# A change to a kernel

A Trainium2 kernel in raw Bass. Each change is traced through the code before it is run; then its result is given, and at the end why.

## The inputs

From the reference program:

~~~python
kernel_name = 'mk_flamingo_gated_d1_seqx_r8_8b3bd0'
~~~

The reference program's inputs, by name, type and shape:

~~~text
x: float32 [2, 256, 256]
ctx_512: float32 [2, 512, 64]
g_xattn: float32 [1]
g_ffn: float32 [1]
L0_xattn_Wq: float32 [256, 256]
L0_xattn_Wkv_expand: float32 [512, 64]
L0_xattn_Wout: float32 [256, 256]
L0_ffn_router_weight: float32 [64, 256]
L0_ffn_gate_up_proj: float32 [64, 256, 192]
L0_ffn_down_proj: float32 [64, 96, 256]
~~~

## The kernel

This version passes the check below. Parts that the changes do not touch are left out, as marked.

~~~python
from contextlib import ExitStack
import concourse.bass as bass
from concourse import mybir
ALU = mybir.AluOpType
ACT = mybir.ActivationFunctionType
AX = mybir.AxisListType
F32 = mybir.dt.float32
BF16 = mybir.dt.bfloat16
F16 = mybir.dt.float16
F32R = mybir.dt.float32r
U32 = mybir.dt.uint32
P = 128
B, S, H = 2, 256, 256
NH, HD, L = 16, 16, 64
E, I, TOPK, CAP = 64, 96, 8, 128
TILES = B * S // P
QT = S // P
# ... lines 18 to 20 left out
QUADS = B * NH // 4
# ... lines 22 to 24 left out
WORK = 4352
# ... lines 26 to 28 left out
XE_SEMS = 8
# ... lines 30 to 32 left out
NO_TOKEN = TILES * P
NO_ROW = EARLY * CAP
CHUNK = 4
ROUTES = ((0, 1), (2,), (3,))
ROWS = GATHERED * TOPK
RANKS = TILES * TOPK
SINGLES = 9
FIRST_FOUND = 5
FAR = 1024
MAGIC = float(3 << 22)
NOT_CHOSEN = -1e30
# ... lines 44 to 48 left out
def flamingo_moe(nc, x, ctx_kv, g_xattn, g_ffn, wq, wkv, wout, router, gate_up, down, out):
    with ExitStack() as stack:
        def sb(name, shape, dt=F32):
            return stack.enter_context(nc.sbuf_tensor(name, shape, dt))
        def sem(name):
            return stack.enter_context(nc.semaphore(name))
        scores = stack.enter_context(nc.psum_tensor("scores", [P, 4, 512], F32))
        bank = [scores[:, j, :] for j in range(4)]
        bank += [stack.enter_context(nc.psum_tensor(f"bank{i}", [P, 512], F32)) for i in range(4, 8)]
        xn2_dram = nc.dram_tensor("xn2_dram", (TILES * P + 1, XW), F32, kind="Internal").ap()
        ye_dram = nc.dram_tensor("ye_dram", (EARLY * CAP + 1, H), F32, kind="Internal").ap()
        gate_w = sb("gate_w", [P, E, KC * 2 * I])
        down_all = sb("down_all", [P, E, H])
        x_sb = sb("x_sb", [P, TILES, H])
        xn = sb("xn", [P, TILES, H])
# ... lines 64 to 74 left out
        gates = sb("gates", [P, 2])
        parity = sb("parity", [P, 2])
        minus_one = sb("minus_one", [P, 2])
# ... lines 78 to 83 stand in the diff
        logvar = sb("logvar", [P, TILES])
        rstd = sb("rstd", [P, TILES])
        negtop = sb("negtop", [P, TILES])
        rmean = sb("rmean", [P, 1])
        sum8 = sb("sum8", [P, TILES])
        exp8 = sb("exp8", [P, TILES, TOPK])
        share = sb("share", [P, TILES])
        place1 = sb("place1", [P, TILES, E])
        slot_token = sb("slot_token", [P, E], U32)
        row8 = sb("row8", [P, ROWS], U32)
# ... lines 94 to 97 left out
        y_high = [sb(f"y_high{b}", [P, H], F32R) for b in range(2)]
        y_low = [sb(f"y_low{b}", [P, H], F32R) for b in range(2)]
        work = sb("work", [P, WORK])
        def carver(tensor, words):
            used = [0]
            def take(n, dt=F32, parts=P):
                a = tensor[0:parts, used[0]:used[0] + n]
                used[0] += n
                assert used[0] <= words
                return a if dt == F32 else a.bitcast(dt)
            return take
# ... lines 109 to 111 left out
        take = carver(reserved, reserved_words)
# ... lines 113 to 122 left out
        take = carver(reserved, reserved_words)
        take(reserved_words - RANK_CHUNKS * CHUNK * KC * 2 * I)
        rank_expert = take(RANKS * E // 2, F16).rearrange("p (r e) -> p r e", e=E)
        rank_place = [take(TOPK * CAP // 2, F16).rearrange("p (k s) -> p k s", s=CAP) for _ in range(TILES)]
        take = carver(xe[:].rearrange("p r n -> p (r n)"), XE_RING * XW)
        wq_sb = take(KC * H).rearrange("p (o i) -> p o i", o=KC)
        wout_sb = take(KC * H).rearrange("p (o i) -> p o i", o=KC)
        tops = take(2 * QT * P).rearrange("p (y t c) -> p y t c", y=2, t=QT)
        take = carver(work, WORK)
        woT = take(GROUPS * H).rearrange("p (g n) -> p g n", g=GROUPS)
        attT = take(GROUPS * S).rearrange("p (g t) -> p g t", g=GROUPS)
        rden = take(S)
        x1T = take(QT * KC * P).rearrange("p (t k n) -> p t k n", t=QT, k=KC)
        router_sb = take(H, parts=E)
        shifted = [take(S) for _ in range(2)]
        take = carver(work, WORK)
        onehot = [take(TILES * P // 2, F16).rearrange("p (t s) -> p t s", t=TILES) for _ in range(2)]
        y_sb = [take(H) for _ in range(Y_RING)]
# ... lines 141 to 145 left out
        rp = take(TILES * E).rearrange("p (t e) -> p t e", t=TILES)
        rp2 = take(TILES * E).rearrange("p (t e) -> p t e", t=TILES)
        far = take(TILES * E).rearrange("p (t e) -> p t e", t=TILES)
        rselb = take(TILES * E // 2, BF16).rearrange("p (t e) -> p t e", t=TILES)
        top = take(RANKS).rearrange("p (t k) -> p t k", t=TILES)
        far8 = take(RANKS)
# ... lines 152 to 157 stand in the diff
        def xe_of(e):
            if e < XE_RING:
                return xe[:, e, :], 0
            if e < XE_SEMS:
                at = (e - XE_RING) * XW
                return xn[:].rearrange("p t h -> p (t h)")[:, at:at + XW], 0
            at = (e - XE_SEMS) * XW
            return used_gates[:, at:at + XW], used_up(at + XW)
        def weight_of(e):
            return xe_of(e)[0][:, H + e:H + e + 1]
        def row_of(c):
# ... lines 169 to 175 stand in the diff
        gate_w_in, down_w_in = sem("gate_w_in"), sem("down_w_in")
        gate_w_late_in = [sem(f"gate_w_late_in{c}") for c in range((E - RESERVED) // CHUNK)]
        ident_built, eps_built, consts, warm_built = sem("ident_built"), sem("eps_built"), sem("consts"), sem("warm_built")
        parity_built, v_zeroed, k_act, k_dve = sem("parity_built"), sem("v_zeroed"), sem("k_act"), sem("k_dve")
        wkv_turned, ctx_turned, wq_turned, router_turned, wout_turned, xn_turned = (
            sem(n) for n in ("wkv_turned", "ctx_turned", "wq_turned", "router_turned", "wout_turned", "xn_turned"))
        wqT_done, wkvT_done, ctxT_done, woT_done, rT_done = (
            sem(n) for n in ("wqT_done", "wkvT_done", "ctxT_done", "woT_done", "rT_done"))
        xn_done, xnT_act, xnT_dve = sem("xn_done"), sem("xnT_act"), sem("xnT_dve")
        var_done, log_done, rstd_done = sem("var_done"), sem("log_done"), sem("rstd_done")
        k_mm, v_mm, v_done = sem("k_mm"), sem("v_mm"), sem("v_done")
        q_mm, q_act, q_dve = sem("q_mm"), sem("q_act"), sem("q_dve")
        scored, topped, tops_turned, shifted_done = (sem(n) for n in ("scored", "topped", "tops_turned", "shifted_done"))
        scored_again, exped, causal, pv_done = (sem(n) for n in ("scored_again", "exped", "causal", "pv_done"))
        router_centred = sem("router_centred")
        den_logged, rden_done = sem("den_logged"), sem("rden_done")
# ... lines 192 to 197 stand in the diff
        onehot_done, slots_mm, slots_done, rows_ready = (
            sem(n) for n in ("onehot_done", "slots_mm", "slots_done", "rows_ready"))
        places_known, distances, ranked_act, ranked_done, ranked_mm, all_slots = (
            sem(n) for n in ("places_known", "distances", "ranked_act", "ranked_done", "ranked_mm", "all_slots"))
        xe_in = [sem(f"xe_in{i}") for i in range(XE_SEMS)]
        xe_turned, xeT_done, gu_mm, silu_done, hid_done, hid_turned, hT_done, y_mm, y_done = (
            sem(n) for n in ("xe_turned", "xeT_done", "gu_mm", "silu_done", "hid_done", "hid_turned",
                             "hT_done", "y_mm", "y_done"))
        y_out = [sem(f"y_out{i}") for i in range(Y_RING)]
        y_high_done, y_low_done, scatter_done, scattered = (
            sem(n) for n in ("y_high_done", "y_low_done", "scatter_done", "scattered"))
        zero_built, zero_stored = sem("zero_built"), sem("zero_stored")
        row_in = [sem(f"row_in{c}") for c in range(ROWS)]
        shared_done, out_act, out_dve, stored = sem("shared_done"), sem("out_act"), sem("out_dve"), sem("stored")
        dve_step = sem("dve_step")
# ... lines 213 to 217 left out
        def turned_tops_in(i):
            return bank[4 if i == 0 else 7 if i < QUADS - 1 else 0]
# ... lines 220 to 225 left out
            return (bank[7], bank[7], bank[2])[n]
        def turned_in(n):
            return (bank[7], bank[3], bank[4])[n]
# ... lines 229 to 235 stand in the diff
            return spread_in(e) + 2
        def halves(b):
            return b[:].rearrange("p (g t) -> p g t", g=GROUPS)
        block = stack.enter_context(nc.Block())
        @block.sync
        def _(sp):
            def load_x(b):
                sp.dma_start(x_sb[:, QT * b:QT * b + QT, :], x_tiles[:, QT * b:QT * b + QT, :]).then_inc(x_in[b], 16)
            load_x(0)
            sp.dma_start(wq_sb, wq.rearrange("(o p) i -> p o i", p=P)).then_inc(wq_in, 16)
            load_x(1)
            sp.dma_start(wout_sb, wout.rearrange("(o p) i -> p o i", p=P)).then_inc(wout_in, 16)
            sp.dma_start(router_sb, router).then_inc(router_in, 16)
            sp.wait_ge(x_in[0], 16)
            sp.wait_ge(wkv_in, 16)
            sp.wait_ge(ctx_in, 32)
            sp.wait_ge(wq_in, 16)
            sp.wait_ge(x_in[1], 16)
            def load_gate(e, n, signal):
                sp.dma_start(gate_w[:, e:e + n, :].rearrange("p e (c f) -> p e c f", c=KC),
                             gate_up[e:e + n].rearrange("e (c p) f -> p e c f", c=KC)).then_inc(signal, 16)
            for e in range(0, E, CHUNK):
                if e < RESERVED:
                    load_gate(e, CHUNK, gate_w_in)
                sp.dma_start(down_w[:, e:e + CHUNK, :],
                             down[e:e + CHUNK].rearrange("e i h -> i e h")).then_inc(down_w_in, 16)
            sp.wait_ge(zero_built, 1)
# ... lines 263 to 275 stand in the diff
            for e in range(EARLY):
                sp.wait_ge(y_done, e + 1)
                sp.dma_start(ye_dram[e * CAP:e * CAP + CAP, :], y_sb[e % Y_RING]).then_inc(y_out[e % Y_RING], 16)
                late = RESERVED + e - LATE_FROM
                if RESERVED <= late < E:
                    if late == E - RANK_CHUNKS * CHUNK:
                        sp.wait_ge(all_slots, 1)
                    load_gate(late, 1, gate_w_late_in[(late - RESERVED) // CHUNK])
            sp.wait_ge(out_act, 1)
            sp.dma_start(out_tiles[:, 0, :], xn[:, 0, :]).then_inc(stored, 16)
            sp.wait_ge(out_dve, 1)
            sp.dma_start(out_tiles[:, SHARED, :], xn[:, SHARED, :]).then_inc(stored, 16)
            sp.wait_ge(stored, 16 * TILES)
        @block.gpsimd
        def _(pool):
# ... lines 291 to 315 left out
            def count_up(out, pattern, base, per_partition):
                const(pool.iota(out, pattern=pattern, base=base, channel_multiplier=per_partition,
                                allow_small_or_imprecise_dtypes=True))
# ... lines 319 to 324 stand in the diff
            pool.wait_ge(consts, n_consts[0])
            pool.memset(zero_row, 0.0).then_inc(zero_built, 1)
            pool.wait_ge(zero_built, 1)
# ... lines 328 to 334 stand in the diff
            for i in range(QUADS):
                causal_probs(i)
            last_token, last_row = pool.to_reg(NO_TOKEN), pool.to_reg(NO_ROW)
            for t in ROUTES[0]:
# ... lines 339 to 344 stand in the diff
                rows, free_after = xe_of(e)
                if e < SINGLES:
                    pool.wait_ge(slots_done, e + 1)
# ... lines 348 to 351 left out
                if e >= SINGLES:
                    pool.wait_ge(gu_mm, max(free_after, e - LEAD - (e - SINGLES) // GAIN))
                pool.indirect_dma_start(
                    out=rows, out_offset=None, in_=xn2_dram,
                    in_offset=bass.IndirectOffsetOnAxis(ap=slot_token[:, e:e + 1], axis=0),
                    bounds_check=last_token, oob_is_err=False).then_inc(xe_in[e % XE_SEMS], 16)
# ... lines 358 to 360 left out
            for c in range(ROWS):
                rows, free_after = row_of(c)
                pool.wait_ge(gu_mm, max(free_after, min(E, ROWS_FROM + 2 * c // 3)))
                pool.indirect_dma_start(
                    out=rows, out_offset=None, in_=ye_dram,
                    in_offset=bass.IndirectOffsetOnAxis(ap=row8[:, c:c + 1], axis=0),
                    bounds_check=last_row, oob_is_err=False).then_inc(row_in[c], 16)
        @block.tensor
        def _(pe):
# ... lines 370 to 374 left out
            def stay_warm(b, times):
                for _ in range(times):
                    nc.tensor.matmul(b[:], warm[:], warm[:].unsqueeze(1).broadcast_to([P, 4, P]), start=True, stop=True)
# ... lines 378 to 390 left out
            def turn_xn(b, k, into):
                turn_blocks([(xn[:, QT * b + t, k * P:k * P + P], into[:, t * P:t * P + P]) for t in range(QT)], xn_turned)
            def score(i):
# ... lines 394 to 399 left out
                for qt, cols in enumerate((slice(0, P), slice(P, 3 * P))):
                    for j in range(4):
                        rows, at = slice(HP * j, HP * j + HP), b * S
# ... lines 403 to 407 left out
            def turn_tops(i):
                pe.wait_ge(topped, 2 * i + 2)
                turn_blocks([(tops[:, i % 2, t, :], turned_tops_in(i)[:, t * P:t * P + P]) for t in range(QT)], tops_turned)
            def score_again(i, p):
                b, g, y = quad_of(i)
                pe.wait_ge(shifted_done, i + 1)
                if i or p:
                    pe.wait_ge(exped, 4 * i + 2 * p)
                for kt, cols in enumerate((slice(0, 2 * P), slice(2 * P, 3 * P))):
                    for j in (2 * p, 2 * p + 1):
                        rows, at = slice(HP * j, HP * j + HP), b * S
                        last = nc.tensor.matmul(bank[4 + j % 2][:, cols], kT[rows, y, g, at + kt * P:at + kt * P + P],
                                                shifted[i % 2][rows, kt * P:S], start=(kt == 0), stop=True,
                                                skip_group_check=True)
                        if kt:
# ... lines 423 to 432 stand in the diff
                        last = nc.tensor.matmul(bank[6][HP * j:HP * j + HP, den * S + kt * P:den * S + S], weights,
                                                probT[i % 2][:, j, kt * 2 * P:2 * P + kt * P],
                                                start=(y == 0 and kt == 0 and den == 0),
                                                stop=(y == 1 and kt == 1), skip_group_check=True)
                if kt:
                    last.then_inc(pv_done, 1)
            def project(n):
                pe.wait_ge(attT_done, GROUPS * (1 if n == 0 else B))
                for c, t in enumerate(ROUTES[n]):
                    for g in range(GROUPS):
                        last = nc.tensor.matmul(projected_in(n)[:, c * H:c * H + H], attT[:, g, t % QT * P:t % QT * P + P],
                                                woT[:, g, :], start=(g == 0), stop=(g == GROUPS - 1))
                last.then_inc(projected, 1)
            def turn_x1(n):
                pe.wait_ge(x1_done, n + 1)
                turn_blocks([(x_sb[:, t, k * P:k * P + P], turned_in(n)[:, (c * KC + k) * P:(c * KC + k + 1) * P])
                             for c, t in enumerate(ROUTES[n]) for k in range(KC)], x1_turned)
            def logits(n):
                pe.wait_ge(x1T_done, n + 1)
                for t in ROUTES[n]:
                    for k in range(KC):
                        last = nc.tensor.matmul(logits_of(t), x1T[:, t % QT, k, :], rT[:, k, :],
                                                start=(k == 0), stop=(k == KC - 1))
                last.then_inc(logits_done, 1)
            def count(n):
                pe.wait_ge(selected, n + 1)
                for c, t in enumerate(ROUTES[n]):
                    for q in range(t + 1):
                        last = nc.tensor.matmul(counts_of(n)[:, c, :], earlier[:] if q == t else ones[:],
                                                rselb[:, q, :], start=(q == 0), stop=(q == t))
                last.then_inc(counted, 1)
# ... lines 464 to 477 left out
            pe.wait_ge(xn_done, QT)
# ... lines 479 to 494 left out
            for i in range(QUADS):
# ... lines 496 to 523 left out
                if i == 0:
# ... lines 525 to 531 left out
                    stay_warm(bank[6], 4)
                elif i == 1:
                    for g in range(GROUPS):
                        queries(g, 1, bank[7][:, g * S:g * S + S])
                elif i == 2:
                    values_in(1, bank[7])
                elif i == 3:
# ... lines 539 to 541 left out
                elif i == 4:
# ... lines 543 to 545 left out
                elif i == 5:
                    project(0)
                elif i == 6:
                    turn_x1(0)
                elif i == 7:
                    stay_warm(bank[3], 3)
                    count(0)
                if i:
                    attend(i - 1, 0)
                score_again(i, 1)
                if i:
# ... lines 557 to 579 stand in the diff
                pe.wait_ge(onehot_done, e + 1)
                if e:
                    pe.wait_ge(slots_done, e)
                for t in range(TILES):
                    last = nc.tensor.matmul(bank[0][:, 0:1], onehot[e % 2][:, t, :], ids16[:, t:t + 1],
                                            start=(t == 0), stop=(t == TILES - 1))
                last.then_inc(slots_mm, 1)
            def find_ranked(t):
                if t == 0:
                    pe.wait_ge(ranked_act, 1)
                else:
                    pe.wait_ge(ranked_done, t)
# ... lines 592 to 598 stand in the diff
                if e:
                    pe.wait_ge(xeT_done, e)
                rows = xe_of(e)[0][:, 0:H].rearrange("s (c p) -> s c p", c=KC)
# ... lines 602 to 614 left out
            def scatter_of(e):
# ... lines 616 to 618 left out
                for t in range(SHARED if e < EARLY else TILES):
                    first = t >= SHARED and e == EARLY
                    for part in (0, 1):
                        last = nc.tensor.matmul(bank[6 + t // 2][:, t % 2 * H:t % 2 * H + H],
                                                scatter[e % 2][:, t * P:t * P + P], (y_high, y_low)[part][e % 2][:],
                                                start=(first and t % 2 == 0 and part == 0),
                                                stop=(e == E - 1 and part == 1), skip_group_check=True)
                    if e == E - 1 and t == SHARED - 1:
                        last.then_inc(shared_done, 1)
# ... lines 628 to 636 stand in the diff
                pe.wait_ge(hid_done, e + 1)
# ... lines 638 to 647 stand in the diff
                if 0 <= s < E:
# ... lines 649 to 658 stand in the diff
                            pe.wait_ge(all_slots, 1)
                        scatter_of(e)
                if 0 <= s - 2 < E:
# ... lines 662 to 667 stand in the diff
        def _(act):
            copy = nc.scalar.copy
            act.dma_start(wkv_sb, wkv.rearrange("(p r) l -> p r l", r=4)).then_inc(wkv_in, 16)
            for b in range(B):
                act.dma_start(ctx_sb[:, QT * b:QT * b + QT, :],
                              ctx_kv[b, 0:S, :].rearrange("(p t) l -> p t l", t=QT)).then_inc(ctx_in, 16)
            nc.scalar.preload_act_table_set("natural_log_exp_and_others")
            def spread(n, tiles):
                act.wait_ge(eps_built, 1)
                act.wait_ge(var_done, n + 1)
                nc.scalar.activation(logvar[:, tiles], mv[:, tiles, 1], ACT.Ln, bias=eps[:]).then_inc(log_done, 1)
                act.wait_ge(log_done, n + 1)
                nc.scalar.activation(rstd[:, tiles], logvar[:, tiles], ACT.Exp, scale=-0.5).then_inc(rstd_done, 1)
            def keys(y, b):
                nc.scalar.activation(kT[:, y, :, b * S:b * S + S], halves(bank[5 + b]), ACT.Identity,
                                     bias=minus_one[:, y:y + 1], scale=parity[:, y:y + 1]).then_inc(k_act, 1)
            def keep_values(b, a):
                v_in = a[:].rearrange("p (t h d) -> p t h d", t=QT, d=HD)
                for y in range(2):
                    copy(v_sb[:, QT * b:QT * b + QT, y::2, y * HD:y * HD + HD], v_in[:, :, y::2, :]).then_inc(v_done, 1)
            def queries(y, b, into, a):
                nc.scalar.activation(into, a, ACT.Copy, scale=parity[:, y:y + 1]).then_inc(q_act, 1)
# ... lines 690 to 693 left out
            spread(0, slice(0, QT))
            act.wait_ge(wq_turned, 1)
            nc.scalar.activation(wqT.rearrange("p k n -> p (k n)"), bank[4][:], ACT.Copy,
                                 scale=float(HD) ** -0.5).then_inc(wqT_done, 1)
# ... lines 698 to 702 left out
            spread(1, slice(QT, TILES))
# ... lines 704 to 712 left out
            def exps(i, p):
                if i >= 2 and p == 0:
                    act.wait_ge(pv_done, i - 1)
                for j in (2 * p, 2 * p + 1):
                    act.wait_ge(scored_again, 4 * i + j + 1)
                    nc.scalar.activation(probT[i % 2][:, j, :], bank[4 + j % 2][:, 0:3 * P], ACT.Exp).then_inc(exped, 1)
            def invert_sums(pair):
                act.wait_ge(pv_done, 2 * pair + 2)
                if pair:
                    act.wait_ge(attT_done, pair)
                nc.scalar.activation(rden, bank[6][:, S:2 * S], ACT.Ln).then_inc(den_logged, 1)
                act.wait_ge(den_logged, pair + 1)
                nc.scalar.activation(rden, rden, ACT.Exp, scale=-1.0).then_inc(rden_done, 1)
            def keep_x1T(n):
                act.wait_ge(x1_turned, n + 1)
                tiles = slice(0, QT) if n == 0 else slice(n - 1, n)
                wide = len(ROUTES[n]) * KC * P
                copy(x1T[:, tiles].rearrange("p t k n -> p (t k n)"), turned_in(n)[:, 0:wide]).then_inc(x1T_done, 1)
            def exp_logits(n):
# ... lines 732 to 738 stand in the diff
            for i in range(QUADS):
                if i >= 3 and i % 2:
                    invert_sums(i // 2 - 1)
                if i == 6:
                    spread(2, slice(0, QT))
# ... lines 744 to 747 left out
                elif i == 1:
# ... lines 749 to 751 left out
                elif i == 2:
                    act.wait_ge(v_mm, 2)
                    keep_values(1, bank[7])
                elif i == 3:
# ... lines 756 to 758 left out
                    nc.scalar.activation(tgates[:], gates[:], ACT.Exp, scale=2.0).then_inc(gates_exped, 1)
                elif i == 4:
                    act.wait_ge(router_turned, 1)
                    copy(rT[:].rearrange("p k n -> p (k n)"), bank[7][:, 0:KC * E]).then_inc(rT_done, 1)
                elif i == 6:
                    keep_x1T(0)
# ... lines 765 to 784 stand in the diff
                    act.wait_ge(xe_turned, e + 1)
                    if e >= 2:
                        act.wait_ge(gu_mm, e - 1)
                    copy(xeT[e % 2].rearrange("p k t -> p (k t)"), bank[1][:, 0:KC * P]).then_inc(xeT_done, 1)
                if 0 <= s < E:
# ... lines 790 to 793 left out
                    nc.scalar.activation(sil[e % 2], bank[3 + e % 2][:, 0:I], ACT.Silu).then_inc(silu_done, 1)
                if 0 <= s - 2 < E:
# ... lines 796 to 800 left out
                    nc.scalar.activation(y_sb[e % Y_RING], y_bank(e)[:, 0:H], ACT.Copy,
                                         scale=weight_of(e)).then_inc(y_done, 1)
# ... lines 803 to 809 left out
            for t in range(SHARED):
                copy(xn[:, t, :], bank[6][:, t * H:t * H + H]).then_inc(out_act, 1)
            act.wait_ge(out_act, 2)
            act.dma_start(out_tiles[:, 1, :], xn[:, 1, :]).then_inc(stored, 16)
            act.wait_ge(out_dve, 2)
            act.dma_start(out_tiles[:, SHARED + 1, :], xn[:, SHARED + 1, :]).then_inc(stored, 16)
        @block.vector
        def _(dve):
            v = nc.vector
            steps = [0]
            def then(ins):
                steps[0] += 1
                ins.then_inc(dve_step, 1)
                dve.wait_ge(dve_step, steps[0])
# ... lines 824 to 837 left out
            def moments(tiles):
                for t in tiles:
                    last = v.bn_stats(stats[:, t, :], x_sb[:, t, :])
                then(last)
                for t in tiles:
                    last = v.bn_aggr(mv[:, t, :], stats[:, t, :])
                last.then_inc(var_done, 1)
            def normalise(n, tiles, signal):
                dve.wait_ge(rstd_done, n + 1)
                for t in tiles:
                    v.tensor_scalar(xn[:, t, :], x_sb[:, t, :], mv[:, t, 0:1], rstd[:, t:t + 1],
                                    ALU.subtract, ALU.mult).then_inc(signal, 1)
# ... lines 850 to 864 left out
            def normalise_values(pair):
# ... lines 866 to 868 left out
                v.tensor_tensor(attT[:, pair % GROUPS, :], bank[6][:, 0:S], rden, ALU.mult).then_inc(attT_done, 1)
# ... lines 870 to 877 left out
            def queries(g, a):
                v.tensor_scalar(qT[:, 0, g, 0:S], a, parity[:, 0:1], None, ALU.mult).then_inc(q_dve, 1)
            def keys(y, b):
                v.tensor_scalar(kT[:, y, :, b * S:b * S + S], halves(bank[5 + b]), parity[:, y:y + 1],
                                minus_one[:, y:y + 1], ALU.mult, ALU.add).then_inc(k_dve, 1)
# ... lines 883 to 886 left out
            normalise(1, range(QT, TILES), xn_done)
# ... lines 888 to 890 left out
            def open_gates():
                dve.wait_ge(gates_exped, 1)
                then(v.tensor_scalar(tgates[:], tgates[:], 1.0, None, ALU.add))
                then(v.reciprocal(tgates[:], tgates[:]))
                v.tensor_scalar(tgates[:], tgates[:], -2.0, 1.0, ALU.mult, ALU.add).then_inc(tanh_done, 1)
            def centre_router():
                dve.wait_ge(router_in, 16)
                then(v.tensor_reduce(rmean[0:E], router_sb, AX.X, ALU.add))
                then(v.tensor_scalar(rmean[0:E], rmean[0:E], 1.0 / H, None, ALU.mult))
                v.tensor_scalar(router_sb, router_sb, rmean[0:E], None, ALU.subtract).then_inc(router_centred, 1)
            def residual(n):
                dve.wait_ge(tanh_done, 1)
                dve.wait_ge(projected, n + 1)
                for c, t in enumerate(ROUTES[n]):
# ... lines 905 to 913 stand in the diff
                for t in ROUTES[n]:
                    last = v.max(top[:, t, :], logits_of(t))
                then(last)
# ... lines 917 to 932 stand in the diff
                tiles = tiles_of(n)
                dve.wait_ge(selected, n + 1)
                then(v.tensor_tensor(far[:, tiles, :], rselb[:, tiles, :],
                                     expert_far[:].unsqueeze(1).broadcast_to([P, len(ROUTES[n]), E]), ALU.mult))
            def place(n):
                tiles = tiles_of(n)
                dve.wait_ge(counted, n + 1)
                v.scalar_tensor_tensor(out=place1[:, tiles, :], in0=counts_of(n), scalar=1.0, in1=rselb[:, tiles, :],
                                       op0=ALU.add, op1=ALU.mult).then_inc(placed, 1)
            def rank_experts(b):
                tiles, ranks = slice(QT * b, QT * b + QT), slice(QT * b * TOPK, QT * (b + 1) * TOPK)
                dve.wait_ge(placed, 1 if b == 0 else len(ROUTES))
                then(v.tensor_tensor(far[:, tiles, :], far[:, tiles, :], place1[:, tiles, :], ALU.subtract))
                for t in range(QT * b, QT * b + QT):
                    last = v.max(far8[:, t * TOPK:t * TOPK + TOPK], far[:, t, :])
                then(last)
                then(v.tensor_scalar(up8[:, ranks], far8[:, ranks], 1.0 / FAR, 0.2495, ALU.mult, ALU.add))
                then(v.tensor_scalar(up8[:, ranks], up8[:, ranks], MAGIC, -MAGIC, ALU.add, ALU.add))
                v.scalar_tensor_tensor(out=place8[:, ranks], in0=up8[:, ranks], scalar=float(FAR),
                                       in1=far8[:, ranks], op0=ALU.mult, op1=ALU.subtract).then_inc(places_known, 1)
                dve.wait_ge(places_known, b + 1)
            def mark_experts(b, part):
                t = QT * b + part
                ranks = slice(t * TOPK, t * TOPK + TOPK)
                then(v.tensor_tensor(rank_expert[:, ranks, :], expert_up[:].unsqueeze(1).broadcast_to([P, TOPK, E]),
                                     up8[:, ranks].unsqueeze(2).broadcast_to([P, TOPK, E]), ALU.is_equal))
                then(v.tensor_scalar(rank_expert[:, ranks, :], rank_expert[:, ranks, :], ids[:, t:t + 1], None, ALU.mult))
# ... lines 960 to 963 left out
            def read_ranked():
                dve.wait_ge(ranked_mm, TILES)
                v.tensor_scalar(slot_token[:, SINGLES:E], bank[7][:, TILES * E + SINGLES:TILES * E + E],
                                float(NO_TOKEN), None, ALU.add).then_inc(all_slots, 1)
            def find_rows():
                up, place_in = up8[:, SHARED * TOPK:RANKS], place8[:, SHARED * TOPK:RANKS]
                past, row = past8[:, 0:ROWS], far8[:, SHARED * TOPK:RANKS]
                v.tensor_scalar(past, place_in, float(CAP), float(NO_ROW), ALU.is_gt, ALU.mult)
                then(v.scalar_tensor_tensor(out=row, in0=up, scalar=-float(CAP), in1=place_in, op0=ALU.mult, op1=ALU.add))
                then(v.scalar_tensor_tensor(out=row, in0=row, scalar=float(E * CAP - 1), in1=past,
                                            op0=ALU.add, op1=ALU.max))
                v.tensor_scalar(row8[:], row, float(NO_ROW), None, ALU.min).then_inc(rows_ready, 1)
            def add_row(c):
                t = SHARED + c // TOPK
                dve.wait_ge(row_in[c], 16)
                then(v.tensor_tensor(x_sb[:, t, :], x_sb[:, t, :], row_of(c)[0], ALU.add))
            for i in range(QUADS):
# ... lines 981 to 984 left out
                if i == 6:
                    normalise(2, ROUTES[0], xn2_done)
                if i >= 3 and i % 2:
                    normalise_values(i // 2 - 1)
                if i + 1 < QUADS:
                    find_tops(i + 1)
                if i == 2:
                    centre_router()
                if i == 4:
# ... lines 994 to 1022 stand in the diff
                for t in range(TILES):
                    last = v.tensor_scalar(onehot[e % 2][:, t, :], slot1[:], place1[:, t, e:e + 1], None, ALU.is_equal)
                last.then_inc(onehot_done, 1)
            def read_slots(e):
                dve.wait_ge(slots_mm, e + 1)
                v.tensor_scalar(slot_token[:, e:e + 1], bank[0][:, 0:1], float(NO_TOKEN), None,
                                ALU.add).then_inc(slots_done, 1)
            dve.wait_ge(placed, len(ROUTES))
            def hide(e):
                dve.wait_ge(silu_done, e + 1)
                if e >= 2:
                    dve.wait_ge(hid_turned, e - 1)
                v.tensor_tensor(hid[e % 2], sil[e % 2], bank[3 + e % 2][:, I:2 * I], ALU.mult).then_inc(hid_done, 1)
            for e in range(FIRST_FOUND):
# ... lines 1037 to 1065 stand in the diff
                elif s == 20:
                    find_rows()
                for e in range(E):
# ... lines 1069 to 1075 left out
                    dve.wait_ge(y_done, e + 1)
                    v.tensor_copy(y_high[e % 2][:], y_sb[e % Y_RING]).then_inc(y_high_done, 1)
                    dve.wait_ge(y_high_done, e + 1)
                    v.tensor_tensor(y_low[e % 2][:], y_sb[e % Y_RING], y_high[e % 2][:].bitcast(F32),
                                    ALU.subtract).then_inc(y_low_done, 1)
# ... lines 1081 to 1084 left out
            for t in range(SHARED, TILES):
                v.tensor_tensor(xn[:, t, :], bank[6 + t // 2][:, t % 2 * H:t % 2 * H + H], x_sb[:, t, :],
# ... lines 1087 to 1089 left out
_OUTS = [((B, S, H), 'float32')]
# ... lines 1091 to 1108 left out
~~~

## The check

Each version is built for the chip and then run in the instruction-level simulator with its race detector on. The run must end, and the outputs must be finite and agree with the reference within bounds. A version can fail by a data race, a semaphore race, a deadlock, NaN or inf, wrong values, a read of memory that it has not written, or a refusal by the build. The simulator fills memory that was never written with NaN and refuses most reads of bytes that still belong to an earlier tile.

## Change 1, to the kernel above

~~~diff
--- before.py
+++ after.py
@@ -78,6 +78,7 @@
         warm = sb("warm", [P, P], BF16)
         tgates = sb("tgates", [P, 2])
         eps = sb("eps", [P, 1])
+        first_token = sb("first_token", [P, 1], U32)
         one = sb("one", [P, 1])
         stats = sb("stats", [P, TILES, 6])
         mv = sb("mv", [P, TILES, 2])
@@ -152,6 +153,9 @@
         up8 = take(RANKS)
         place8 = take(RANKS)
         past8 = take(RANKS)
+        take = carver(work, WORK)
+        take(2048)
+        unread = take(H)
         used_gates = gate_w[:].rearrange("p e n -> p (e n)")
         def used_up(word):
             return (word - 1) // (KC * 2 * I) + 1
@@ -169,7 +173,7 @@
             at = (E - XE_SEMS) * XW + c * H
             return used_gates[:, at:at + H], used_up(at + H)
         def y_bank(e):
-            return bank[0 if e % 2 else 2]
+            return bank[0 if e % 2 and e > 2 else 2]
         x_in = [sem(f"x_in{b}") for b in range(B)]
         wq_in, ctx_in, wkv_in, wout_in, router_in, gates_in = (
             sem(n) for n in ("wq_in", "ctx_in", "wkv_in", "wout_in", "router_in", "gates_in"))
@@ -192,6 +196,8 @@
         attT_done, projected, x1_done = (sem(n) for n in ("attT_done", "projected", "x1_done"))
         gates_exped, tanh_done = sem("gates_exped"), sem("tanh_done")
         xn2_done, xn2_stored, xn2_first_stored = sem("xn2_done"), sem("xn2_stored"), sem("xn2_first_stored")
+        unread_in, xn2_pool, weighted_pool = sem("unread_in"), sem("xn2_pool"), sem("weighted_pool")
+        summed, share_done = sem("summed"), sem("share_done")
         x1_turned, x1T_done, logits_done = sem("x1_turned"), sem("x1T_done"), sem("logits_done")
         top_done, logits_exped, selected, counted, placed, weighted = (
             sem(n) for n in ("top_done", "logits_exped", "selected", "counted", "placed", "weighted"))
@@ -229,7 +235,7 @@
         def tiles_of(n):
             return slice(ROUTES[n][0], ROUTES[n][-1] + 1)
         def found_in(s):
-            return {0: (5,), 1: (6,), 2: (7, 8)}.get(s, ())
+            return (FIRST_FOUND + s - 1,) if 1 <= s <= SINGLES - FIRST_FOUND else ()
         def spread_in(e):
             return e + (4 if e < 8 else 3 if e < 16 else 2)
         def scattered_in(e):
@@ -263,13 +269,16 @@
             sp.dma_start(xn2_dram[NO_TOKEN:NO_TOKEN + 1, :], zero_row).then_inc(zero_stored, 16)
             sp.dma_start(ye_dram[NO_ROW:NO_ROW + 1, :], zero_row[:, 0:H]).then_inc(zero_stored, 16)
             def store_weights(n):
-                sp.wait_ge(weighted, n + 1)
+                if n == 0:
+                    sp.wait_ge(weighted, 1)
+                else:
+                    sp.wait_ge(weighted_pool, n)
                 tiles = tiles_of(n)
                 sp.dma_start(xn2_dram[tiles.start * P:tiles.stop * P, H:XW].rearrange("(t p) e -> p t e", p=P),
                              rp[:, tiles, :]).then_inc(xn2_stored, 16)
             store_weights(0)
             for t in range(QT, TILES):
-                sp.wait_ge(xn2_done, t + 1)
+                sp.wait_ge(xn2_pool, t - QT + 1)
                 sp.dma_start(xn2_dram[t * P:t * P + P, 0:H], xn[:, t, :]).then_inc(xn2_stored, 16)
             store_weights(1)
             store_weights(2)
@@ -319,6 +328,7 @@
             count_up(slot1[:], [[1, P]], 1, 0)
             count_up(ids[:], [[P, TILES]], -NO_TOKEN, 1)
             count_up(ids16[:], [[P, TILES]], -NO_TOKEN, 1)
+            count_up(first_token[:], [[0, 1]], 0, 0)
             count_up(tokens[:], [[1, TILES * P]], 0, 0)
             count_up(expert_up[:], [[-1, E]], E, 0)
             count_up(expert_far[:], [[-FAR, E]], E * FAR, 0)
@@ -328,7 +338,7 @@
             def causal_probs(i):
                 for p in range(2):
                     pool.wait_ge(exped, 4 * i + 2 * p + 2)
-                    for c in (0, 2):
+                    for c in (2, 0) if p == 0 else (0, 2):
                         part = probT[i % 2][:, 2 * p:2 * p + 2, c * P:c * P + P]
                         pool.affine_select(out=part, in_=part, compare_op=ALU.is_ge, fill=0.0, base=0,
                                            pattern=[[0, 2], [1, P]], channel_multiplier=-1).then_inc(causal, 1)
@@ -339,6 +349,20 @@
                 pool.wait_ge(xn2_done, t + 1)
                 pool.dma_start(xn2_dram[t * P:t * P + P, 0:H], xn[:, t, :]).then_inc(xn2_first_stored, 16)
             pool.wait_ge(zero_stored, 32)
+            pool.indirect_dma_start(
+                out=unread, out_offset=None, in_=x.rearrange("b s h -> (b s) h"),
+                in_offset=bass.IndirectOffsetOnAxis(ap=first_token[:], axis=0),
+                bounds_check=last_token, oob_is_err=False).then_inc(unread_in, 16)
+            pool.wait_ge(rstd_done, 4)
+            for t in range(QT, TILES):
+                pool.tensor_scalar(xn[:, t, :], x_sb[:, t, :], mv[:, t, 0:1], rstd[:, t:t + 1],
+                                   ALU.subtract, ALU.mult).then_inc(xn2_pool, 1)
+            pool.wait_ge(share_done, 1)
+            for t in range(QT, TILES):
+                pool.wait_ge(logits_exped, t + 1)
+                pool.tensor_scalar(rp[:, t, :], rp[:, t, :], share[:, t:t + 1], tgates[:, 1:2],
+                                   ALU.mult, ALU.mult).then_inc(weighted_pool, 1)
+            pool.wait_ge(unread_in, 16)
             pool.wait_ge(xn2_first_stored, 16 * QT)
             pool.wait_ge(xn2_stored, 16 * (QT + len(ROUTES)))
             for e in range(E):
@@ -423,10 +447,9 @@
                             last.then_inc(scored_again, 1)
             def attend(i, kt):
                 b, g, y = quad_of(i)
-                if kt == 0:
-                    pe.wait_ge(causal, 4 * i + 4)
-                    if y == 0 and i:
-                        pe.wait_ge(attT_done, i // 2)
+                pe.wait_ge(causal, 4 * i + 3 + kt)
+                if kt == 0 and y == 0 and i:
+                    pe.wait_ge(attT_done, i // 2)
                 for den in (0, 1):
                     for j in range(4):
                         weights = ones_of[:, y, :] if den else v_sb[:, QT * b + kt, 8 * g + 2 * j + y, :]
@@ -557,23 +580,24 @@
                     attend(i - 1, 1)
                 if i == 6:
                     logits(0)
-            stay_warm(bank[3], 8)
+            stay_warm(bank[3], 4)
             attend(QUADS - 1, 0)
             attend(QUADS - 1, 1)
             stay_warm(bank[3], 6)
             project(1)
             project(2)
-            pe.wait_ge(exped, 4 * QUADS)
-            stay_warm(bank[5], 6)
             turn_x1(1)
+            stay_warm(bank[1], 2)
+            turn_x1(2)
             logits(1)
-            turn_x1(2)
+            stay_warm(bank[1], 2)
             logits(2)
-            for n in (1, 2):
-                count(n)
+            stay_warm(bank[1], 3)
+            count(1)
             for t in range(SHARED):
                 nc.tensor.matmul(bank[6][:, t * H:t * H + H], ident[:], x_sb[:, t, :], start=(t == 0), stop=False,
                                  skip_group_check=True)
+            count(2)
             pe.wait_ge(gate_w_in, 16 * (RESERVED // CHUNK))
             pe.wait_ge(down_w_in, 16 * (E // CHUNK))
             def find_slots(e):
@@ -592,7 +616,7 @@
                 for k in range(TOPK):
                     r = t * TOPK + k
                     last = nc.tensor.matmul(bank[7][:, TILES * E:TILES * E + E], rank_place[t][:, k, :],
-                                            rank_expert[:, r, :], start=(r == 0), stop=(r == RANKS - 1))
+                                            rank_expert[:, r, :], start=(t == 1 and k == 0), stop=(r == RANKS - 1))
                 last.then_inc(ranked_mm, 1)
             def turn_rows(e):
                 pe.wait_ge(xe_in[e % XE_SEMS], 16 * (e // XE_SEMS) + 16)
@@ -628,9 +652,11 @@
                 last.then_inc(scattered, 1)
             def down_of(e):
                 pe.wait_ge(hT_done, e + 1)
-                if e >= 2:
+                if e >= 3:
                     pe.wait_ge(y_done, e - 1)
-                elif e == 1:
+                elif e:
+                    pe.wait_ge(y_done, e)
+                if e == 3:
                     pe.wait_ge(slots_done, SINGLES)
                 nc.tensor.matmul(y_bank(e)[:, 0:H], hT[e % 2], down_w[:, e, :], start=True, stop=True).then_inc(y_mm, 1)
             def turn_hidden(e):
@@ -638,10 +664,13 @@
                 if e:
                     pe.wait_ge(hT_done, e)
                 nc.tensor.transpose(bank[5][0:I, 0:P], hid[e % 2], ident[:]).then_inc(hid_turned, 1)
-            stay_warm(bank[0], 5)
+            find_ranked(1)
+            stay_warm(bank[1], 2)
             for e in range(FIRST_FOUND):
                 find_slots(e)
-                stay_warm(bank[4], 2)
+                if e + 1 < FIRST_FOUND:
+                    stay_warm(bank[4], 2)
+            find_ranked(0)
             for s in range(-1, E + 4):
                 if s + 1 < E and s:
                     turn_rows(s + 1)
@@ -649,10 +678,6 @@
                     gate_up_of(s)
                 if s == 0:
                     turn_rows(s + 1)
-                for e in found_in(s):
-                    find_slots(e)
-                if s in (1, 3, 4, 5):
-                    find_ranked((1, 3, 4, 5).index(s))
                 for e in range(E):
                     if scattered_in(e) == s and s < E:
                         if e == EARLY:
@@ -662,6 +687,10 @@
                     down_of(s - 2)
                 if 0 <= s - 1 < E:
                     turn_hidden(s - 1)
+                for e in found_in(s):
+                    find_slots(e)
+                if s in (4, 5):
+                    find_ranked(s - 2)
                 if s >= E:
                     scatter_of(s - 4)
         @block.scalar
@@ -732,7 +761,7 @@
                 act.wait_ge(top_done, n + 1)
                 for t in ROUTES[n]:
                     nc.scalar.activation(exp8[:, t, :], top[:, t, :], ACT.Exp, bias=negtop[:, t:t + 1],
-                                         scale=rstd[:, t:t + 1], accum_out=sum8[:, t:t + 1])
+                                         scale=rstd[:, t:t + 1], accum_out=sum8[:, t:t + 1]).then_inc(summed, 1)
                 for t in ROUTES[n]:
                     nc.scalar.activation(rp[:, t, :], logits_of(t), ACT.Exp, bias=negtop[:, t:t + 1],
                                          scale=rstd[:, t:t + 1]).then_inc(logits_exped, 1)
@@ -765,20 +794,20 @@
                 elif i == 7:
                     exp_logits(0)
                 exps(i, 1)
+            invert_sums(QUADS // 2 - 1)
+            for n in (1, 2):
+                keep_x1T(n)
+            spread(3, slice(QT, TILES))
+            for n in (1, 2):
+                exp_logits(n)
+            nc.scalar.preload_act_table(ACT.Silu)
             act.wait_ge(places_known, 1)
             act.wait_ge(consts, n_consts[0])
             for k in range(TOPK):
                 nc.scalar.activation(rank_place[0][:, k, :], slot1[:], ACT.Abs, bias=place8[:, k:k + 1],
                                      scale=-1.0).then_inc(distances, 1)
-            invert_sums(QUADS // 2 - 1)
             act.wait_ge(distances, TOPK)
             nc.scalar.activation(rank_place[0], rank_place[0], ACT.Relu, bias=one[:], scale=-1.0).then_inc(ranked_act, 1)
-            for n in (1, 2):
-                keep_x1T(n)
-                spread(2 + n, tiles_of(n))
-            for n in (1, 2):
-                exp_logits(n)
-            nc.scalar.preload_act_table(ACT.Silu)
             for s in range(-1, E + 3):
                 if s + 1 < E:
                     e = s + 1
@@ -905,9 +934,9 @@
                     last = v.scalar_tensor_tensor(out=x_sb[:, t, :], in0=projected_in(n)[:, c * H:c * H + H],
                                                   scalar=tgates[:, 0:1], in1=x_sb[:, t, :], op0=ALU.mult, op1=ALU.add)
                 last.then_inc(x1_done, 1)
-            def spread_of(n):
+            def spread_of(n, tiles):
                 dve.wait_ge(x1_done, n + 1)
-                moments(ROUTES[n])
+                moments(tiles)
             def choose(n):
                 dve.wait_ge(logits_done, n + 1)
                 tiles = tiles_of(n)
@@ -917,16 +946,15 @@
                 for t in ROUTES[n]:
                     last = v.match_replace(rp2[:, t, :], top[:, t, :], logits_of(t), NOT_CHOSEN)
                 then(last)
-                v.tensor_scalar(rselb[:, tiles, :], rp2[:, tiles, :], NOT_CHOSEN, None, ALU.is_le).then_inc(selected, 1)
-                dve.wait_ge(rstd_done, n + 3)
+                dve.wait_ge(rstd_done, min(n, 1) + 3)
                 for t in ROUTES[n]:
                     last = v.tensor_scalar(negtop[:, t:t + 1], top[:, t, 0:1], rstd[:, t:t + 1], -1.0, ALU.mult, ALU.mult)
                 last.then_inc(top_done, 1)
-            def weigh(n):
-                tiles = tiles_of(n)
-                dve.wait_ge(logits_exped, tiles.stop)
-                then(v.reciprocal(share[:, tiles], sum8[:, tiles]))
-                for t in ROUTES[n]:
+                v.tensor_scalar(rselb[:, tiles, :], rp2[:, tiles, :], NOT_CHOSEN, None, ALU.is_le).then_inc(selected, 1)
+            def weigh():
+                dve.wait_ge(logits_exped, QT)
+                then(v.reciprocal(share[:, 0:QT], sum8[:, 0:QT]))
+                for t in ROUTES[0]:
                     last = v.tensor_scalar(rp[:, t, :], rp[:, t, :], share[:, t:t + 1], tgates[:, 1:2], ALU.mult, ALU.mult)
                 last.then_inc(weighted, 1)
             def count_far(n):
@@ -994,29 +1022,27 @@
                     open_gates()
                 if i == 5:
                     residual(0)
-                    spread_of(0)
+                    spread_of(0, ROUTES[0])
                 if i == 7:
                     dve.wait_ge(consts, n_consts[0])
                     choose(0)
                     count_far(0)
                     place(0)
-                    weigh(0)
+                    weigh()
                     rank_experts(0)
                     mark_experts(0, 0)
                     mark_experts(0, 1)
             normalise_values(QUADS // 2 - 1)
             mark_places(1)
             residual(1)
-            spread_of(1)
             residual(2)
+            spread_of(2, range(QT, TILES))
             choose(1)
-            spread_of(2)
-            normalise(3, ROUTES[1], xn2_done)
             choose(2)
-            normalise(4, ROUTES[2], xn2_done)
-            for n in (1, 2):
-                place(n)
-                weigh(n)
+            place(1)
+            dve.wait_ge(summed, TILES)
+            v.reciprocal(share[:, QT:TILES], sum8[:, QT:TILES]).then_inc(share_done, 1)
+            place(2)
             def mark_slots(e):
                 if e >= 2:
                     dve.wait_ge(slots_mm, e - 1)
@@ -1037,29 +1063,29 @@
                 mark_slots(e)
                 if e != 1:
                     read_slots(max(e - 1, 0))
+            read_slots(FIRST_FOUND - 1)
             for n in (1, 2):
                 count_far(n)
             rank_experts(1)
-            read_slots(FIRST_FOUND - 1)
             for s in range(E + 3):
                 if s < E:
                     hide(s)
                 if s == 0:
                     mark_slots(5)
                     mark_slots(6)
+                elif s == 1:
                     read_slots(5)
-                elif s == 1:
+                    mark_slots(7)
+                    mark_experts(1, 0)
+                elif s == 2:
                     read_slots(6)
-                    mark_slots(7)
                     mark_slots(8)
-                elif s == 2:
+                    mark_experts(1, 1)
+                elif s == 3:
                     read_slots(7)
-                    read_slots(8)
-                    mark_experts(1, 0)
-                elif s == 3:
-                    mark_experts(1, 1)
                     mark_places(2)
                 elif s == 4:
+                    read_slots(8)
                     mark_places(3)
                 elif s == 5:
                     read_ranked()
~~~

### Trace

1. The diff in order.
 - New `first_token`; `unread` at `work[2048:2304]`; `y_bank(1)` moves from bank 0 to bank 2.
 - New semaphores `unread_in`, `xn2_pool`, `weighted_pool`, `summed`, `share_done`; `found_in` becomes one expert per s, 1..4.
 - SP store waits are retargeted to the Pool semaphores.
 - Pool: an extra iota, mask order changed, a dummy gather, and normalisation and weighting of tiles 2 and 3.
 - PE: finer `causal` wait, tail reordered, a wait on `exped` removed, `find_ranked` order 1, 0, 2, 3, new `down_of` waits.
 - ACT: `summed` increments, rank placement of tile 0 after `exp_logits`, one joint `spread(3, ...)`.
 - DVE: `top_done` before `selected`, one `moments` for tiles 2 and 3, `weigh` for tiles 0 and 1 only, slot marking rescheduled.

2. Does `causal` at 4i+3 cover the masks of kt=0? The increments for quad i are (p0,c2)=1, (p0,c0)=2, (p1,c0)=3, (p1,c2)=4. kt=0 reads columns 0:256, which need both c=0 masks, present at 3. kt=1 reads 256:384 and waits for 4. Pool's wait before p=1 is `exped` 4i+4, so the unmasked part is complete too. Closed.

3. Is the removed `pe.wait_ge(exped, 4 * QUADS)` still needed for bank 4 in `turn_x1(2)`? `attend(7, 1)` waits `causal` 32, and Pool reached that only after `exped` 32. Banks 4 and 5 have been read. Closed.

4. Who owns `work[2048:2304]`? With GROUPS=2 the first carving is woT 0:512, attT to 1024, rden to 1280, x1T to 1792, router to 2048, then `shifted[0]` 2048:2304 and `shifted[1]` 2304:2560. The last reader of `shifted[0]` is `score_again(6)`. Pool has passed `exped` 32 in `causal_probs(7)`, which needs the scores of quad 7, later on PE. The DMA therefore follows the reader.
 Could rp, rp2, far and the others lie there? They are contiguous, and `choose(0)` and `exp_logits(0)` write them in quad 7 beside x1T and `shifted[1]`, so a block starting at 2048 would already collide with `shifted[1]`. Their exact base is left out. Expert-loop buffers there are written only after row gathers, and Pool waits `unread_in` 16 before the first gather. Closed as far as printed.

5. Is the dummy gather legal? `first_token` is iota [[0,1]], base 0: index 0 everywhere, U32. The destination is [128,256] and the source is x as [512,256]. The bound 512 is one above the last row, but only index 0 is used. Nothing reads `unread`, so its values do not matter. `count_up` adds it to `n_consts[0]`, and Pool waited for `consts` before this.

6. Moment counts. `moments` runs for the two batches, `spread_of(0, ...)` and `spread_of(2, ...)`: `var_done` 4. ACT runs `spread` 0, 1, 2, 3: `rstd_done` 4. `choose` waits 3, 4, 4. Pool waits 4. All can be met.

7. Can the tail deadlock? DVE residual(1), residual(2) give `x1_done` 2, 3. PE turns both. ACT keeps both (`x1T_done` 2, 3) into separate x1T slots 0 and 1, then spreads. PE computes logits(1), logits(2). DVE chooses both, setting `top_done` and `selected` 2, 3. PE counts. DVE place(1) waits `counted` 2, then `summed` 4 (2+1+1 accumulating activations), then place(2). Nothing there waits on Pool's new work. No cycle.

8. Pool work. xn tiles 2 and 3: reads of x_sb, mv and rstd follow `rstd_done` 4 transitively; both operands of `tensor_scalar` are SBUF and fp32. The SP stores wait `xn2_pool` 1 and 2. rp tile t waits `logits_exped` t+1 and `share_done`, which on DVE follows the tgates write. The SP stores wait `weighted_pool` 1 and 2. `xn2_stored` still reaches 16*(2+3)=80 before gathers 5..7 overwrite xn. Closed.

9. Slot flow. Before the loop slots 0..4 are read. PE finds 5, 6, 7, 8 at s=1..4; DVE marks 5 and 6 at s=0, 7 at s=1, 8 at s=2, and reads 5, 6, 7, 8 at s=1..4. `mark_slots(8)` needs `slots_mm` 7, given by find 6 at s=2, and DVE read slot 6 just before. find 8 needs `slots_done` 8, from DVE at s=3. `turn_rows(5)` at s=4 uses slot 5 read at s=1. Met.

10. `y_bank`: experts 0, 1, 2 use bank 2; 3 uses bank 0; 4 uses bank 2. `down_of(1)` waits `y_done` 1, `down_of(2)` waits 2, `down_of(3)` at s=5 waits `slots_done` 9, which DVE gives at s=4, and `down_of(4)` waits `y_done` 3. Every reuse is ordered and bank 0 is free of slot reads.

11. Ranked group. Order is 1, 0, 2, 3; `start` is on t==1, k==0 and `stop` on r==31. Tile 1 needs `ranked_done` 1, tile 0 `ranked_act`, tile 2 DVE s=3, tile 3 DVE s=4. `read_ranked` at s=5 waits `ranked_mm` 4. No other start in bank 7 occurs between them before the scatter, which waits `all_slots`. Sums are order-free integers.

12. Does `find_ranked(1)` meet a reader of bank 7? It now follows `count(2)` directly, while DVE place(2) may read the counts and ACT may read logits. The Trainium skill's PSUM page says two engines in one bank and quadrant collide whatever the columns. The definitions of `logits_of` and `counts_of` are left out. The ranked columns 256:320 at least share no bytes with a 256-column block below. The earlier schedule already ran logits(2) beside choose(1), and count(2) beside place(1), with no order, so those pairs cannot be in one bank if such sharing is caught. This stays open, as do the new warm-up matmuls in bank 1.

13. ACT now writes `rank_place[0]` later; PE reads it after `ranked_act`, and the late weight load over that area waits `all_slots`. Abs reads place8 columns 0..7, while `rank_experts(1)` writes 16..31. Disjoint.

14. Every printed count and wait resolves. The riskiest new access is the early bank 7 write in `find_ranked(1)`, whose possible partners are unprinted; of the printed accesses, the riskiest is the `unread` DMA, closed by `pool.wait_ge(unread_in, 16)` and the earlier `exped` 32. The forecast is a pass, with a bank race as the main remaining chance.

Verdict before the run: it passes the check (chance of passing: 73 in 100).

### Result

The version passed the check. It also gave the right result on a Trainium2 chip.

## Why change 1 passed

A near version deadlocked:

~~~text
DeadlockException: Deadlock detected!
simulate(): machine quiescent with 12 timeline(s) still parked — deadlock:
  Core 0: PE waits for DVE, DVE waits for PE.
  Core 0: PE is stuck at I-1265 (Matmult, kernel.py:659): slots_done (Sem184) is 7 and must be >= 9. DVE I-3979 (TensorScalarPtr, kernel.py:1052) would add 1, but DVE is stuck at it; 1 more instruction would add to it.
  Core 0: DVE is stuck at I-3979 (TensorScalarPtr, kernel.py:1052): slots_mm (Sem183) is 7 and must be >= 8. PE I-1274 (Matmult, kernel.py:608) would add 1, but comes 7 instructions after I-1265, where PE is stuck; 1 more instruction would add to it.
[cut]
~~~

From that version to this one:

~~~diff
--- before.py
+++ after.py
@@ -174,5 +174,5 @@
             return used_gates[:, at:at + H], used_up(at + H)
         def y_bank(e):
-            return bank[0 if e % 2 else 2]
+            return bank[0 if e % 2 and e > 2 else 2]
         x_in = [sem(f"x_in{b}") for b in range(B)]
         wq_in, ctx_in, wkv_in, wout_in, router_in, gates_in = (
@@ -653,7 +653,9 @@
             def down_of(e):
                 pe.wait_ge(hT_done, e + 1)
-                if e >= 2:
+                if e >= 3:
                     pe.wait_ge(y_done, e - 1)
-                elif e == 1:
+                elif e:
+                    pe.wait_ge(y_done, e)
+                if e == 3:
                     pe.wait_ge(slots_done, SINGLES)
                 nc.tensor.matmul(y_bank(e)[:, 0:H], hT[e % 2], down_w[:, e, :], start=True, stop=True).then_inc(y_mm, 1)
~~~

The easiest place to break is the `slots_done` wait in `down_of`, because slots 5 to 8 are found inside the loop, at s=1 to 4, and now after `down_of(s - 2)` in each pass of PE. Code arithmetic decides it. PE finds slots 5, 6, 7, 8 at s=1 to 4, and DVE reads them at s=1 to 4. `if e == 3:` places the wait for `SINGLES` (9) at s=5, behind `find_slots(8)` in PE order. The other half is `bank[0 if e % 2 and e > 2 else 2]`: expert 1 no longer writes bank 0, which still holds slot results. It shares bank 2 with experts 0 and 2, and `pe.wait_ge(y_done, e)` orders that reuse.

The near version kept the wait at `elif e == 1`, so PE met it at s=3, ahead of `find_slots(7)`. The message shows this: PE I-1265 has `slots_done` at 7 and needs 9; DVE I-3979, `read_slots(7)`, has `slots_mm` at 7 and needs 8; the supplying I-1274 comes 7 instructions after I-1265. The remaining slot 8 is the "1 more instruction". The message states the cycle, and the `down_of` hunk removes it by moving the wait to expert 3; the `y_bank` hunk keeps expert 1 off bank 0, so that the later wait is still early enough. This version also gave the right result on the chip.

The trace in hindsight. Steps 9 and 10 decided it: `slots_done` 9 comes from DVE at s=4, after PE's `find_slots(8)` in the same pass, and `down_of(3)` waits for it at s=5. The near version's deadlock confirms that order matters. Step 14 ranked the early bank 7 write and the `unread` DMA as riskiest, not this wait. Step 12 left bank 7 and bank 1 open because `logits_of` and `counts_of` are left out; the simulator reported no conflict there. Step 4 rested partly on a left-out base for rp, and ruled out only a block starting at 2048. Steps 8, 11 and 13 also lean on left-out placements or helper bodies.

To carry over. When producers in a software-pipelined loop move to later passes, check that every wait for their total count stands behind the last producer in its own engine's order, and that a bank they still use is not reused before that wait.
